# A change to a kernel

A Trainium2 kernel in raw Bass. Each change is traced through the code before it is run; then its result is given, and at the end why.

## The inputs

From the reference program:

~~~python
kernel_name = 'mk_recurrent_d2_jaxref_r8_1112e0'
~~~

The reference program's inputs, by name, type and shape:

~~~text
L0_attn_x: float32 [16, 256, 128]
L0_attn_W_qkv: float32 [384, 128]
L0_attn_W_out: float32 [128, 128]
L0_attn_b_out: float32 [128]
L0_ffn_gate_w: float32 [128, 8]
L0_ffn_w1: float32 [8, 128, 64]
L0_ffn_b1: float32 [8, 64]
L0_ffn_w2: float32 [8, 64, 128]
L0_ffn_b2: float32 [8, 128]
L1_attn_theta_K: float32 [128, 128]
L1_attn_theta_V: float32 [128, 128]
L1_attn_theta_Q: float32 [128, 128]
L1_attn_W0: float32 [128, 128]
L1_attn_b0: float32 [128]
L1_ffn_Wg: float32 [128, 8]
L1_ffn_W1: float32 [8, 128, 512]
L1_ffn_b1: float32 [8, 512]
L1_ffn_W2: float32 [8, 512, 128]
L1_ffn_b2: float32 [8, 128]
~~~

## The kernel

This version passes the check below. Parts that the changes do not touch are left out, as marked.

~~~python
from contextlib import ExitStack
import concourse.bass as bass
from concourse import mybir
F32 = mybir.dt.float32
BF16 = mybir.dt.bfloat16
I32 = mybir.dt.int32
U32 = mybir.dt.uint32
ALU = mybir.AluOpType
ACT = mybir.ActivationFunctionType
AX = mybir.AxisListType
P = 128
LN_EPS = 1e-5
ATT_EPS = 1e-6
NORM_EPS = 1e-9
LR = 0.01
RSQRT_SEED = 0x5F3759DF
EXP_FLOOR = -87.0
HUGE = float(1 << 60)
TILES = 4
LEVELS = 7
BASE = 16
FIRST = BASE.bit_length() - 1
BLOCKS = P // BASE
DIAG = BASE * (BASE + 1)
TILE_ROOM = BLOCKS * BASE * (P + 1)
NEWTON = 3
HALVES = 2
UNIT = HALVES * P
RING = 4
ROW = P + 2
COL_ID, COL_W = P, P + 1
CHOICES = 2
ENDS = ((0, 1), (1, 2), (2, 4), (4, 6), (6, 7), (7, 8))
YBUFS = 4
SLOT = P // TILES
PARTS = 3
XBUFS = 5
HALF = P // 2
GATES_LAG = 2
FIRST_IDLE = 12
IDLE = 2
WIDE = (0, 1, 6, 7)
FIRST_X = 2
ROOTS_TO = {0: 1, 1: 3, 3: 8}
ORDER = (
# ... lines 46 to 94 left out
def two_block_kernel(nc, x, W_qkv, W_out, b_out, gate_w, w1_0, b1_0, w2_0, b2_0,
                     theta_K, theta_V, theta_Q, W0, b0, Wg, W1, b1, W2, b2, out):
    seqs, seq_len, D = x.shape
    E = gate_w.shape[1]
    HID0 = E * w1_0.shape[2]
    F = W1.shape[2]
# ... lines 101 to 104 left out
    JF = F // P
    HT = E * JF
    tokens = n_tiles * P
    REGION = tokens + UNIT
    MIN_UNITS = 3
    FIRST_UNITS = 1
    FIRST_ALL = FIRST_UNITS * E
    FILLINGS = 2 + RING
    GROUP_SENDS = 16 * CHOICES * TILES
    GW = TILES * P
    RATE = 2.0 * LR / D
    x_rows = x.rearrange("s (h p) d -> p (s h) d", p=P)
    out_rows = out.rearrange("s (h p) d -> p (s h) d", p=P)
    routed = nc.dram_tensor("routed", (E * REGION, ROW), F32, kind="Internal").ap()
    results = nc.dram_tensor("results", (CHOICES * tokens + (FILLINGS + YBUFS) * UNIT, D), F32, kind="Internal").ap()
    n_room = nc.dram_tensor("n_room", (TILES, TILE_ROOM), F32, kind="Internal").ap()
    inv_room = nc.dram_tensor("inv_room", (2, TILES, TILE_ROOM), F32, kind="Internal").ap()
    def whole_rows(room):
        return room[..., 0:P * P]
    def diagonal_blocks(room):
        return (room.rearrange("t (b x) -> (t b) x", b=BLOCKS)[:, 0:BASE * P]
                .rearrange("n (r c) -> n r c", c=P)[:, :, 0:BASE])
    ctx = ExitStack()
    with ctx:
        def sb(name, shape, dt=F32):
            return ctx.enter_context(nc.sbuf_tensor(name, shape, dt))
        def banks(name):
            return ctx.enter_context(nc.psum_tensor(name, [P, 2, 512], F32))
        def sem(name):
            return ctx.enter_context(nc.semaphore(name))
        x_all = sb("x_all", [P, n_tiles, D])
        w1_all = sb("w1_all", [P, E, F])
        w2_all = sb("w2_all", [P, HT, D])
        w1_l0 = sb("w1_l0", [P, E, HID0 // E])
        w2_l0 = sb("w2_l0", [P, J0, D])
# ... lines 140 to 163 left out
        before = sb("before", [P, P], BF16)
# ... lines 165 to 188 left out
        GT = 2 * TILES
# ... lines 190 to 235 left out
        s1 = sb("s1", [P, n_tiles, D])
        ring = sb("ring", [P, RING, HALVES, ROW])
        xu = sb("xu", [P, HALVES, D])
        xuT = sb("xuT", [P, UNIT])
        h1T = sb("h1T", [P, JF, UNIT])
        yw = nat[:, 0:YBUFS * HALVES, :].rearrange("p (i a) d -> p i a d", i=YBUFS)
        yb = sb("yb", [P, HALVES, D])
        y_to = sb("y_to", [P, YBUFS, HALVES], U32)
        spare = sb("spare", [P, YBUFS, HALVES], I32)
        silu_first = sb("silu_first", [P, 1])
        y_wt = sb("y_wt", [P, HALVES])
        def mix1(first, end):
            return w1_all[:, first:end, :].rearrange("p g (t d) -> p (g t) d", d=D)
        res_lower = [w1_all[:, g, :].rearrange("p (a d) -> p a d", d=D) for g in range(groups - 1)] + [nT[0][:, :, :]]
        res_higher = [w2_all[:, g * TILES:(g + 1) * TILES, :] for g in range(groups)]
        psA, psB, psC, psD = (banks(n) for n in ("psA", "psB", "psC", "psD"))
        def rank_bank(g):
            return (psC[:, 1, GW - (TILES + 1) * E:GW] if g == groups - 1 else psA[:, 1, P:P + (TILES + 1) * E])
        def sum_ps_of(g):
            return (psD, psA, psB, psC)[(g - 1) // 2][:, (g - 1) % 2, :]
        def tiles(ps, n=TILES):
            return ps.rearrange("p (t d) -> p t d", d=P)[:, 0:n, :]
        def pairs(ps):
            return ps[:, :, :].rearrange("p b (t d) -> p b t d", t=2)
        def by_pair(m):
            return m.rearrange("p (b t) d -> p b t d", b=2)
        x_in = [sem(f"x_in{i}") for i in range(3)]
        w_nat = sem("w_nat")
        w_small = sem("w_small")
        w_gates = sem("w_gates")
        w_b2 = sem("w_b2")
        w_l0 = sem("w_l0")
        w_l1 = sem("w_l1")
        consts = sem("consts")
        ident_in = sem("ident_in")
        b2_zeroed = sem("b2_zeroed")
        b2_ready = sem("b2_ready")
        pool_order = sem("pool_order")
        prep_ps = sem("prep_ps")
        prep_sb = sem("prep_sb")
        prep_dve = sem("prep_dve")
        dve_order = sem("dve_order")
        apart = sem("apart")
        table_ready = sem("table_ready")
        fill_in = sem("fill_in")
        prefilled = sem("prefilled")
        inv_zeroed = sem("inv_zeroed")
        n_out = sem("n_out")
        n_base_in = sem("n_base_in")
        inv_out = sem("inv_out")
        inv_in = sem("inv_in")
        half_ps = sem("half_ps")
        reach_ready = sem("reach_ready")
        sum_sb = sem("sum_sb")
        lower_in = [sem(f"lower_in{g}") for g in range(groups)]
        res_in = [sem(f"res_in{g}") for g in range(groups)]
        S = {n: sem(n) for n in (
            "roots0_ready", "roots1_ready", "xn0_ready", "xt0_ps", "xt0_ready", "v0_ps", "v0_ready", "lg0_read", "k0_ps", "k0_ready", "q0_ps",
            "q0_ready", "d_ready", "th_ready", "tanh_ready", "sel0_ready", "selb_ready", "tok_ready", "weights_ready",
            "kv0_ps", "kv0_ready", "selT_ps", "selT_ready", "att_ps", "z0_ready", "s0_raw", "s0_ready",
            "hid0_ps", "hg0_ready", "y0_ps", "gg0_ready", "silu0_ready", "x1_ready", "xn1_ready",
            "xt1_ps", "xt1_ready", "res_ps", "res_ready", "lg1_read", "rank_ps", "rank_read", "slots_ready",
            "copy_sent", "rows_sent", "rows_landed",
            "kT_ps", "kT_ready", "qT_ps", "qT_ready", "n_ps", "n_ready", "qk_ps", "qk_ready",
            "cross_ps", "cross_ready", "base_ready",
            *(f"xinv{lv}_ready" for lv in range(FIRST, LEVELS - 1)),
            *(f"xinvT{lv}_ready" for lv in range(FIRST, LEVELS)),
            *(f"join{lv}_ps" for lv in range(FIRST, LEVELS)),
            *(f"p{lv}_ps" for lv in range(FIRST, LEVELS)),
            *(f"p{lv}_ready" for lv in range(FIRST, LEVELS)),
            "xt_ps",
            "u1_ps", "u1_ready", "res2_ps", "res2_ready", "u2_ps", "u2_ready", "o_ps",
            "s1_ready",
            "unit_in",
            "ring_free",
            "xu_ready", "xuT_ps", "xuT_ready",
            "hid_ps",
            "gelu_ready",
            "h1_free",
            "yb_ready",
            "yw_ready",
            *(f"y_sent{i}" for i in range(YBUFS)),
            "y_landed",
            "sum_ps", "mix_ready", "silu1_ready", "x2_ready", "x_out",
        )}
        SEEDED = {"y_landed": YBUFS, "unit_in": 1, "ring_free": RING, "h1_free": JF,
                  "gelu_ready": JF, "yw_ready": HALVES}
        def wait_on(eng, name, value):
            eng.wait_ge(S[name], value + SEEDED.get(name, 0))
        def blocks(m, lv, odd):
            return m.rearrange("p t (n a b) -> p t n a b", a=2, b=1 << lv)[:, :, :, odd, :]
        def halves(ps, lv, odd, g):
            if g in WIDE:
                return blocks(tiles(ps), lv, odd)
            return packed(ps, lv)
        def packed(ps, lv):
            return ps[:, 0:TILES * HALF].rearrange("p (t n b) -> p t n b", t=TILES, b=1 << lv)
        assert J0 == 4 and BASE == 16 and LEVELS == 7 and E == 8
        def gate_tiles(p):
            first = 0 if p < groups else TILES
            return slice(first, GT if p >= GATES_LAG else TILES)
        def first_pass(eng, work, unit_work):
            for entry in ORDER:
                g, step = entry.split(" ", 1)
                if g == "U":
                    what, *k = step.split()
                    unit_work(what, *map(int, k))
                else:
                    work(step, int(g))
        def resid_banks(g):
            return psD if g < FIRST_X else psC if g == groups - 1 else psB
        MAX_UNITS = (CHOICES * tokens) // UNIT + MIN_UNITS * E
        def unit_bounds(eng, first=0, last=E + 1):
            eng.wait_ge(table_ready, 1)
            return [eng.value_load(table[0:1, e:e + 1], min_val=FIRST_ALL, max_val=MAX_UNITS)
                    for e in range(first, last)]
        def other_units(eng, bounds, hid, out, between=lambda: None):
            for e in range(E):
                hid(bounds[e], e)
                out(bounds[e] - 1, e - 1 if e else E - 1, e)
                with eng.Fori(bounds[e] + 1, bounds[e + 1]) as u:
                    hid(u, e)
                    out(u - 1, e, e)
            between()
            out(bounds[E] - 1, E - 1, None)
        block = ctx.enter_context(nc.Block())
        @block.sync
        def _(sp):
# ... lines 364 to 386 left out
            for e in range(E):
                for n in range(MIN_UNITS):
                    at = e * REGION + n * UNIT
                    sp.dma_start(routed[at:at + UNIT, :].rearrange("(a p) d -> p a d", p=P),
                                 ring[:, n + 1 if n else e % 2, :, :]).then_inc(prefilled, 16)
            sp.sem_inc(S["unit_in"], SEEDED["unit_in"])
            def load_unit(u, row):
                wait_on(sp, "unit_in", u * 16)
                sp.sem_inc(apart, 1)
                wait_on(sp, "ring_free", u - RING + 1)
                sp.dma_start(ring[:, bass.ds(u % RING, 1), :, :].rearrange("p r a d -> p (r a) d"),
                             routed[bass.ds(row, UNIT), :].rearrange("(a p) d -> p a d", p=P)
                             ).then_inc(S["unit_in"], 16)
            def work(step, g):
                par = g % 2
                if step == "gram_n":
                    if g:
                        sp.wait_ge(n_base_in, 16 * g)
                        sp.sem_inc(apart, 1)
                    wait_on(sp, "n_ready", g + 1)
                    sp.dma_start(whole_rows(n_room).rearrange("t (p c) -> p t c", p=P), nT[par][:, :, :]
                                 ).then_inc(n_out, 16)
                elif step == "diag":
                    sp.wait_ge(n_out, 16 * (g + 1))
                    if g:
                        sp.sem_inc(apart, 1)
                        wait_on(sp, "base_ready", g)
                    sp.dma_start(n_base[:, 0:BASE * BASE].rearrange("n (r c) -> n r c", c=BASE),
                                 diagonal_blocks(n_room)).then_inc(n_base_in, 16)
                    if g == 1:
                        sp.dma_start(w1_all[:, :, :], W1.rearrange("e d f -> d e f")).then_inc(w_l1, 16)
                    elif g == 2:
                        sp.dma_start(w2_all[:, :, :], W2.rearrange("e f d -> (e f) d")
                                     .rearrange("(k p) d -> p k d", p=P)).then_inc(w_l1, 16)
                    elif g == 3:
                        sp.dma_start(b2_all[:, :, :].rearrange("p e d -> p (e d)"),
                                     b2.rearrange("(a e) d -> a (e d)", a=1).broadcast_to([P, E * D])).then_inc(w_l1, 16)
                elif step == "base":
                    if g == 0:
                        sp.wait_ge(inv_zeroed, 16)
                    else:
                        sp.wait_ge(inv_in, 16 * g)
                    sp.sem_inc(apart, 1)
                    wait_on(sp, "base_ready", g + 1)
                    for k in range(2):
                        sp.dma_start(diagonal_blocks(inv_room[k]),
                                     inv_base[:, k, 0:BASE * BASE].rearrange("n (r c) -> n r c", c=BASE)
                                     ).then_inc(inv_out, 16)
                elif step == "back":
                    sp.wait_ge(inv_out, 32 * (g + 1))
                    if g >= 2:
                        sp.sem_inc(apart, 1)
                        wait_on(sp, "u2_ps", g - 1)
                    sp.dma_start(inv[par].rearrange("p k t c -> p (k t) c"),
                                 whole_rows(inv_room).rearrange("k t (p c) -> p (k t) c", p=P)).then_inc(inv_in, 16)
# ... lines 442 to 459 left out
            for e in range(E):
                with sp.Fori(bounds[e], bounds[e + 1]) as u:
                    load_unit(u, nc.s_assert_within((u - bounds[e] + FIRST_UNITS) * UNIT + e * REGION,
                                                    e * REGION, e * REGION + tokens))
            wait_on(sp, "unit_in", bounds[E] * 16)
            sp.sem_inc(apart, 1)
            sp.sem_inc(S["unit_in"], 2 * 16)
            def load_results(c, g, to, signal):
                at = c * tokens + g * GW
                sp.dma_start(to[g], results[at:at + GW, :].rearrange("(p t) d -> p t d", t=TILES)
                             ).then_inc(signal[g], 16)
            def units_for(g, c):
                return sp.value_load(reach[0:1, 2 * g + c:2 * g + c + 1], min_val=FIRST_ALL, max_val=MAX_UNITS)
            sp.wait_ge(reach_ready, 1)
            for g in range(groups - 2):
                wait_on(sp, "y_landed", units_for(g, 0))
                sp.sem_inc(apart, 1)
                load_results(0, g, res_lower, lower_in)
            wait_on(sp, "y_landed", units_for(0, 1))
            sp.sem_inc(apart, 1)
            load_results(1, 0, res_higher, res_in)
            wait_on(sp, "y_landed", bounds[E - 1])
            sp.sem_inc(apart, 1)
            for g in range(groups - 2, groups):
                load_results(0, g, res_lower, lower_in)
            for g in range(1, groups - 1):
                wait_on(sp, "y_landed", units_for(g, 1))
                sp.sem_inc(apart, 1)
                load_results(1, g, res_higher, res_in)
            wait_on(sp, "y_landed", bounds[E])
            sp.sem_inc(apart, 1)
            load_results(1, groups - 1, res_higher, res_in)
# ... lines 492 to 497 left out
        def _(pool):
            done = [0]
            def ordered(ins):
                ins.then_inc(pool_order, 1)
                done[0] += 1
                pool.wait_ge(pool_order, done[0])
# ... lines 504 to 549 left out
            pool.affine_select(out=before[:, :], in_=before[:, :], compare_op=ALU.is_gt, fill=0.0,
                               base=0, pattern=[[1, P]], channel_multiplier=-1)
            pool.iota(spare[:, :, :], pattern=[[UNIT, YBUFS], [P, HALVES]], channel_multiplier=1,
                      base=CHOICES * tokens + FILLINGS * UNIT)
            for n in range(FILLINGS):
# ... lines 555 to 569 left out
            last.then_inc(consts, 1)
            pool.sem_inc(S["y_landed"], SEEDED["y_landed"])
            def work(step, g):
                par = g % 2
                def ready(*names):
                    for n in names:
                        wait_on(pool, n, g + 1)
                    pool.sem_inc(apart, 1)
                if step == "landed" and g:
                    pool.wait_ge(S["rows_sent"], g * GROUP_SENDS)
                    pool.sem_inc(S["rows_landed"], 1)
                elif step == "copies":
                    ready("xn1_ready")
                    pool.tensor_copy(send[par][:, 1, :, 0:D],
                                     send[par][:, 0, :, 0:D]).then_inc(S["copy_sent"], 1)
                elif step.startswith("send"):
                    t = int(step[4:])
                    if g == 0 and t == 0:
                        pool.wait_ge(prefilled, 16 * E * MIN_UNITS)
                        pool.sem_inc(apart, 1)
                    ready("copy_sent", "weights_ready", "slots_ready")
                    if t:
                        pool.wait_ge(S["rows_sent"], g * GROUP_SENDS + 16 * CHOICES * t)
                    for c in range(CHOICES):
                        pool.indirect_dma_start(
                            routed[:, :], bass.IndirectOffsetOnAxis(ap=slot[par][:, c, t:t + 1], axis=0),
                            send[par][:, c, t, :], None).then_inc(S["rows_sent"], 16)
            def send_results(u, buf):
                for a in range(HALVES):
                    wait_on(pool, "yw_ready", u * HALVES + a + 1)
                    pool.sem_inc(apart, 1)
                    pool.indirect_dma_start(
                        results[:, :], bass.IndirectOffsetOnAxis(ap=y_to[:, buf, a:a + 1], axis=0),
                        yw[:, buf, a, :], None).then_inc(S[f"y_sent{buf}"], 16)
                if not (isinstance(u, int) and u == 0):
                    pool.wait_ge(S[f"y_sent{(buf - 1) % YBUFS}"], (u - buf + (YBUFS if buf else 0)) * (16 * HALVES // YBUFS))
                    pool.sem_inc(S["y_landed"], 1)
            def unit_work(what, k=0):
                if what == "sent":
                    pool.wait_ge(S["rows_sent"], groups * GROUP_SENDS)
                    pool.sem_inc(S["rows_landed"], 1)
                elif what == "out":
                    send_results(k, k % YBUFS)
            first_pass(pool, work, unit_work)
            send_results(FIRST_ALL - 1, (FIRST_ALL - 1) % YBUFS)
            pool.wait_ge(table_ready, 1)
            rounds_end = pool.value_load(table[0:1, 2 * E + 1:2 * E + 2], min_val=FIRST_ALL,
                                         max_val=MAX_UNITS + YBUFS - 1)
            assert FIRST_ALL % YBUFS == 0
            with pool.Fori(FIRST_ALL, rounds_end, YBUFS) as u:
                for buf in range(YBUFS):
                    send_results(u + buf if buf else u, buf)
            pool.wait_ge(S[f"y_sent{YBUFS - 1}"], rounds_end * (16 * HALVES // YBUFS))
            pool.sem_inc(S["y_landed"], 1)
        def load_small(act):
            act.dma_start(b1_nat[0:HT, :], b1.rearrange("e (j p) -> (e j) p", p=P)).then_inc(w_nat, 16)
            act.dma_start(b1_nat[HT:HT + J0, :], b1_0.rearrange("e h -> (e h)")
                          .rearrange("(j p) -> j p", p=P)).then_inc(w_nat, 16)
            act.dma_start(wv_gate0[:, D:], gate_w).then_inc(w_gates, 16)
            act.dma_start(res_gate1[:, D:], Wg).then_inc(w_gates, 16)
        @block.tensor
        def _(pe):
            mm = nc.tensor.matmul
            tr = nc.tensor.transpose
            def idle_products(n, to=psC[:, 1, 0:P]):
                for _ in range(n):
                    mm(to, ident[:, :], ident[:, :], start=True, stop=True)
            pe.wait_ge(ident_in, 1)
            idle_products(FIRST_IDLE)
            pe.wait_ge(consts, 1)
            pe.wait_ge(w_nat, 16 * (8 + 2))
            for n, i in enumerate((NAT_Q, NAT_K, NAT_OUT, NAT_TK)):
                last = tr(psD[:, 0, n * P:(n + 1) * P], nat[:, i, :], ident[:, :])
            last.then_inc(prep_ps, 1)
            for n, i in enumerate((NAT_TQ, NAT_TV, NAT_W0)):
                tr(psD[:, 1, n * P:(n + 1) * P], nat[:, i, :], ident[:, :])
            tr(psD[:, 1, 3 * P:3 * P + HT + J0], b1_nat[:, :],
               ident[0:HT + J0, 0:HT + J0]).then_inc(prep_ps, 1)
            pe.sem_inc(S["h1_free"], SEEDED["h1_free"])
            def col(t):
                return slice(t * P, (t + 1) * P)
            def work(step, g):
                def ready(name, per=1, k=1):
                    wait_on(pe, name, g * per + k)
                ps_x = resid_banks(g)
                par, xT0, xT = g % 2, xnT0[g % 2], xnT1[g % XBUFS]
                if step == "idle":
                    idle_products(IDLE)
                elif step == "wv":
                    pe.wait_ge(prep_sb, 1)
                    mm(psB[:, 0, 0:P], nat[:, NAT_V, :], woutT, start=True, stop=True).then_inc(prep_ps, 1)
                elif step == "weights":
                    pe.wait_ge(prep_sb, 3)
                    mm(psC[:, 0, 0:P], nat[:, NAT_TQ, :], w0T, start=True, stop=True)
                    mm(psB[:, 1, 0:P], nat[:, NAT_TK, :], w0T, start=True, stop=True).then_inc(prep_ps, 1)
                elif step == "xt0":
                    ready("xn0_ready")
                    if g:
                        wait_on(pe, "s0_raw", g)
                    for t in range(TILES):
                        last = tr(psA[:, 0, col(t)], xn[:, t, :], ident[:, :])
                    last.then_inc(S["xt0_ps"], 1)
                elif step == "v":
                    if g == 0:
                        pe.wait_ge(w_gates, 16 * 2)
                        pe.wait_ge(prep_sb, 2)
                    ready("xt0_ready")
                    for t in range(TILES):
                        last = mm(pairs(psA)[:, t // 2, t % 2, 0:D + E], xT0[:, col(t)], wv_gate0[:, :],
                                  start=True, stop=True)
                    last.then_inc(S["v0_ps"], 1)
                elif step == "k":
                    ready("v0_ready")
# ... lines 683 to 779 left out
                elif step == "kT":
                    if g:
                        wait_on(pe, "cross_ready", g)
                    if g == groups - 1:
                        wait_on(pe, "res_ready", groups)
                        wait_on(pe, "lg1_read", groups)
                    mm(psC[:, 0, :], tkT, xT[:, :], start=True, stop=True).then_inc(S["kT_ps"], 1)
                elif step == "qT":
                    if g:
                        wait_on(pe, "qk_ready", g)
                    if g == groups - 1:
                        wait_on(pe, "rank_read", groups)
                    mm(psC[:, 1, :], tqT, xT[:, :], start=True, stop=True).then_inc(S["qT_ps"], 1)
                elif step == "gram_n":
                    ready("kT_ready")
                    for t in range(TILES):
                        last = mm(psC[:, 0, col(t)], kT[:, col(t)], kT[:, col(t)], start=True, stop=True)
                    last.then_inc(S["n_ps"], 1)
                elif step == "gram_q":
                    ready("kT_ready")
                    ready("qT_ready")
                    for t in range(TILES):
                        last = mm(psC[:, 1, col(t)], kT[:, col(t)], qT[:, col(t)], start=True, stop=True)
                    last.then_inc(S["qk_ps"], 1)
                elif step == "gram_x":
                    ready("n_ready")
                    for s in range(2):
                        a, b = col(2 * s), col(2 * s + 1)
                        mm(psC[:, 0, a], kT[:, a], kT[:, b], start=True, stop=True)
                        last = mm(psC[:, 0, b], kT[:, a], qT[:, b], start=True, stop=True)
                    last.then_inc(S["cross_ps"], 1)
                elif step == f"half{LEVELS - 1}":
# ... lines 812 to 878 left out
                    for s in range(2):
                        last = mm(psD[:, 0, col(s)], xinvT[par][:, 2 * s + 1, :], res2[:, s, :],
                                  start=True, stop=True)
                    last.then_inc(S["u2_ps"], 1)
                elif step == "out":
                    if g == 0:
                        pe.wait_ge(prep_sb, 4)
                    ready("qk_ready")
                    ready("u2_ready")
                    for t in range(TILES):
                        o = psD[:, 1, col(t)]
                        mm(o, xT[:, col(t)], m_out[:, :], start=True, stop=False)
                        if t % 2:
                            mm(o, crossT[par][:, t, :], upd[:, t - 1, :], start=False, stop=False)
                        last = mm(o, qkT[par][:, t, :], upd[:, t, :], start=False, stop=True)
                    last.then_inc(S["o_ps"], 1)
            def turn(u):
                pe.wait_ge(S["xu_ready"], u + 1)
                for a in range(HALVES):
                    last = tr(psB[:, 0, col(a)], xu[:, a, :], ident[:, :])
                last.then_inc(S["xuT_ps"], 1)
            def hid(u, e):
                pe.wait_ge(S["xuT_ready"], u + 1)
                for j in range(JF):
                    if j % 2 == 0:
                        wait_on(pe, "gelu_ready", (u - 1) * JF + j + 2)
                    last = mm(psA[:, j // 2, (j % 2) * UNIT:(j % 2 + 1) * UNIT],
                              w1_all[:, e, j * P:(j + 1) * P], xuT[:, :], start=True, stop=True)
                    if j % 2:
                        last.then_inc(S["hid_ps"], 1)
                turn(u + 1)
            def out(u, f, e):
                wait_on(pe, "yw_ready", u * HALVES)
                if e is None:
                    for a in range(HALVES):
                        for k in range(JF):
                            if a == 0:
                                wait_on(pe, "gelu_ready", u * JF + k + 1)
                            last = mm(psC[:, a, 0:D], h1T[:, k, a * P:(a + 1) * P],
                                      w2_all[:, f * JF + k, :], start=(k == 0), stop=(k == JF - 1))
                            if a == HALVES - 1:
                                last.then_inc(S["h1_free"], 1)
                        if a == 0:
                            last.then_inc(half_ps, 1)
                    return
                for k in range(JF):
                    wait_on(pe, "gelu_ready", u * JF + k + 1)
                    for a in range(HALVES):
                        last = mm(psC[:, a, 0:D], h1T[:, k, a * P:(a + 1) * P],
                                  w2_all[:, f * JF + k, :], start=(k == 0), stop=(k == JF - 1))
                    last.then_inc(S["h1_free"], 1)
            def first_out(u):
                wait_on(pe, "yw_ready", u * HALVES)
                for a in range(HALVES):
                    for k in range(JF):
                        if a == 0:
                            wait_on(pe, "gelu_ready", u * JF + k + 1)
                        last = mm(psB[:, 1, col(a)], h1T[:, k, a * P:(a + 1) * P],
                                  w2_all[:, u % E * JF + k, :], start=(k == 0), stop=(k == JF - 1))
                        if a == HALVES - 1:
                            last.then_inc(S["h1_free"], 1)
            def unit_work(what, k=0):
                if what == "first":
                    pe.wait_ge(w_l1, 16 * 3)
                    wait_on(pe, "s0_raw", groups)
                    wait_on(pe, "gg0_ready", groups)
                    wait_on(pe, "res_ready", groups - 1)
                    wait_on(pe, "lg1_read", groups - 1)
                    wait_on(pe, "rank_read", groups - 1)
                    turn(0)
                elif what == "hid":
                    load_bounds(BOUNDS_BY[k])
                    hid(k, k % E)
                elif what == "out":
                    first_out(k)
            bounds = []
            BOUNDS_BY = [min(max(2 * (k - 3), 0) + (k == FIRST_ALL - 1), E + 1) for k in range(FIRST_ALL)]
            def load_bounds(upto):
                if len(bounds) < upto:
                    bounds.extend(unit_bounds(pe, len(bounds), upto))
            first_pass(pe, work, unit_work)
            def lower(g):
                pe.wait_ge(lower_in[g], 16)
                if g == 1:
                    wait_on(pe, "s1_ready", groups)
                elif g == 5:
                    pe.wait_ge(S["xuT_ready"], bounds[E] + 1)
                elif g == 7:
                    wait_on(pe, "yw_ready", bounds[E] * HALVES)
                mm(sum_ps_of(g), ident[:, :], res_lower[g], start=True, stop=False)
            other_units(pe, bounds, hid, out, lambda: lower(1))
            for g in range(2, groups):
                lower(g)
# ... lines 972 to 975 left out
        def _(act):
            load_small(act)
            f = nc.scalar.activation
            act.sem_inc(S["gelu_ready"], SEEDED["gelu_ready"])
            def normalise(to, g, rstd, shift, first, signal):
                for t in range(TILES):
                    last = f(to[:, t, 0:D], x_all[:, g * TILES + t, :], ACT.Identity,
                             scale=rstd[:, first + t:first + t + 1], bias=shift[:, first + t:first + t + 1])
                last.then_inc(S[signal], 1)
            def work(step, g):
                par = g % 2
                def ready(name, per=1, k=1):
                    wait_on(act, name, g * per + k)
# ... lines 989 to 994 left out
                elif step == "weights":
                    f(wT[:, 4:7, :], tiles(psD[:, 1, :], 3), ACT.Copy)
                    f(b1T[:, :], psD[:, 1, 3 * P:3 * P + HT + J0], ACT.Copy).then_inc(prep_sb, 1)
                    act.wait_ge(prep_ps, 4)
                    f(m_out[:, :], psC[:, 0, 0:P], ACT.Copy).then_inc(prep_sb, 1)
                elif step == "cb0":
                    act.wait_ge(w_small, 16 * 2)
# ... lines 1002 to 1057 left out
                elif step == "kT":
                    ready("kT_ps")
                    f(kT[:, :], psC[:, 0, :], ACT.Copy).then_inc(S["kT_ready"], 1)
                elif step == "qT":
                    ready("qT_ps")
                    f(qT[:, :], psC[:, 1, :], ACT.Copy).then_inc(S["qT_ready"], 1)
                elif step == "gram_x":
                    ready("cross_ps")
                    f(crossT[par][:, 0::2, :], tiles(psC[:, 0, :])[:, 0::2, :], ACT.Copy,
                      scale=-RATE, bias=-RATE)
                    f(crossT[par][:, 1::2, :], tiles(psC[:, 0, :])[:, 1::2, :], ACT.Copy,
                      bias=1.0).then_inc(S["cross_ready"], 1)
                elif step == f"half{LEVELS - 1}":
# ... lines 1071 to 1097 left out
            def turned(u):
                act.wait_ge(S["xuT_ps"], u + 1)
                f(xuT[:, :], psB[:, 0, 0:UNIT], ACT.Copy).then_inc(S["xuT_ready"], 1)
            def gelus(u, e):
                for j in range(JF):
                    n = e * JF + j
                    if j % 2 == 0:
                        act.wait_ge(S["hid_ps"], u * (JF // 2) + j // 2 + 1)
                    wait_on(act, "h1_free", (u - 1) * JF + j + 1)
                    f(h1T[:, j, :], psA[:, j // 2, (j % 2) * UNIT:(j % 2 + 1) * UNIT], ACT.Gelu,
                      bias=b1T[:, n:n + 1]).then_inc(S["gelu_ready"], 1)
            def out(u, f, e):
                if e is not None:
                    gelus(u + 1, e)
            def unit_work(what, k=0):
                if what == "first":
                    turned(0)
                elif what == "hid":
                    turned(k + 1)
                elif what == "gelu":
                    gelus(0, 0)
                elif what == "out":
                    gelus(k + 1, (k + 1) % E)
                    if k > FIRST_ALL // 2 - 1:
                        bounds.extend(unit_bounds(act, len(bounds), len(bounds) + (E + 1) // 3))
            bounds = []
            first_pass(act, work, unit_work)
            other_units(act, bounds, lambda u, e: turned(u + 1), out)
            f(silu_first[:, :], b1T[:, 0:1], ACT.Silu)
            act.wait_ge(sum_sb, 1)
# ... lines 1128 to 1132 left out
        def _(dve):
            v = nc.vector
            counted = [0]
            def link(ins):
                ins.then_inc(dve_order, 1)
                counted[0] += 1
                dve.wait_ge(dve_order, counted[0])
            def wait_apart(value, *signals):
                for s in signals:
                    dve.wait_ge(S[s], value)
                dve.sem_inc(apart, 1)
            def weight_products():
                dve.wait_ge(prep_ps, 4)
                dve.wait_ge(prep_sb, 3)
                dve.sem_inc(apart, 1)
                v.tensor_tensor(res_gate1[:, 0:D], tvT, psB[:, 1, 0:P], ALU.subtract).then_inc(prep_dve, 1)
                dve.wait_ge(prep_dve, 1)
                v.tensor_scalar(res_gate1[:, 0:D], res_gate1[:, 0:D], RATE, None, ALU.mult).then_inc(prep_dve, 1)
                dve.sem_inc(S["ring_free"], SEEDED["ring_free"])
                dve.sem_inc(S["yw_ready"], SEEDED["yw_ready"])
                v.tensor_copy(filled[:, :], region0[:, :]).then_inc(prep_dve, 1)
                dve.wait_ge(prep_dve, 3)
            def split_b2():
# ... lines 1156 to 1164 left out
                link(v.tensor_copy(b2_part[2][:, :], b2_rest[:, :]))
                link(v.tensor_scalar(b2_sum[:, :], b2_part[0][:, :], part_of[:, 0:1], None, ALU.mult))
                for k in (1, 2):
                    link(v.tensor_scalar(b2_rest[:, :], b2_part[k][:, :], part_of[:, k:k + 1], None, ALU.mult))
                    link(v.tensor_tensor(b2_sum[:, :], b2_sum[:, :], b2_rest[:, :], ALU.add))
                for t in range(TILES):
# ... lines 1171 to 1173 left out
            def moments(stats, mv, first, n, x_first):
                for t in range(n):
                    last = v.bn_stats(stats[:, first + t, :], x_all[:, x_first + t:x_first + t + 1, :])
                link(last)
                for t in range(n):
                    last = v.bn_aggr(mv[:, first + t, :], stats[:, first + t, :])
                link(last)
            def inverse_roots(rstd, shift, mv, first, n, signal):
                ts = slice(first, first + n)
                r, a, ve, sd = rstd[:, ts], nt_a[:, 0:n], var_e[:, 0:n], seed[:, 0:n]
                link(v.tensor_scalar(ve, mv[:, ts, 1], LN_EPS, None, ALU.add))
                link(v.tensor_scalar(sd, ve.bitcast(I32), 1, None, ALU.logical_shift_right))
                link(v.tensor_scalar(r.bitcast(I32), sd, -1.0, float(RSQRT_SEED), ALU.mult, ALU.add))
                for _ in range(NEWTON):
                    link(v.scalar_tensor_tensor(a, r, -0.5, r, ALU.mult, ALU.mult))
                    link(v.tensor_tensor(a, a, ve, ALU.mult))
                    link(v.scalar_tensor_tensor(r, a, 1.5, r, ALU.add, ALU.mult))
                v.scalar_tensor_tensor(shift[:, ts], mv[:, ts, 0], -1.0, r, ALU.mult,
                                       ALU.mult).then_inc(S[signal], 1)
            def shifted(lg, ts, signal):
                m = max_lg[:, ts]
                link(v.tensor_reduce(m, lg, AX.X, ALU.max))
                v.tensor_tensor(by_pair(d_lg[:, ts, :]), lg,
                                by_pair(m.unsqueeze(2)).broadcast_to([P, 2, 2, E]),
                                ALU.subtract).then_inc(S[signal], 1)
            def within(m, size, row, col, rows, cols):
                at = row * BASE + col
                return (m.rearrange("n (i x) -> n i x", x=size * (BASE + 1))[:, :, at:at + rows * BASE]
                        .rearrange("n i (r c) -> n i r c", c=BASE)[:, :, :, 0:cols])
# ... lines 1203 to 1229 left out
            def work(step, g):
                par = g % 2
                group = slice(g * TILES, (g + 1) * TILES)
                def ready(name, per=1, k=1):
                    wait_on(dve, name, g * per + k)
                def four(m):
                    return m.unsqueeze(1).broadcast_to([P, TILES, P])
                def odd_mask(lv):
                    return blocks(four(mask_lv[:, lv - FIRST, :].bitcast(I32)), lv, 1)
                def gates_of(m):
                    return m[:, gate_tiles(g)]
                def each(m, n=E):
                    return m.unsqueeze(2).broadcast_to([P, m.shape[1], n])
                def twice(m):
                    return m.unsqueeze(1).broadcast_to([P, CHOICES, *m.shape[1:]])
                if step == "stats":
                    if g in (1, 3):
# ... lines 1247 to 1259 left out
                elif step == "floor":
# ... lines 1261 to 1264 left out
                    d = gates_of(d_lg)
                    v.tensor_scalar(d, d, EXP_FLOOR, None, ALU.max).then_inc(S["d_ready"], 1)
                elif step == "sel":
                    ready("d_ready")
# ... lines 1269 to 1324 left out
                elif step == "att":
                    ready("att_ps")
                    link(v.tensor_scalar(z0[:, :].rearrange("p (b t) -> p b t", b=2), pairs(psA)[:, :, :, D],
                                         ATT_EPS, None, ALU.add))
                    v.reciprocal(z0[:, :], z0[:, :]).then_inc(S["z0_ready"], 1)
                elif step == "bias0":
# ... lines 1331 to 1381 left out
                elif step == "gram_n":
                    if g == 0:
                        dve.wait_ge(consts, 3)
                    ready("n_ps")
                    v.scalar_tensor_tensor(nT[par][:, :, :], tiles(psC[:, 0, :]), 1.0, four(mask_n[:, :]),
                                           ALU.add, ALU.mult).then_inc(S["n_ready"], 1)
                elif step == "base":
# ... lines 1389 to 1393 left out
                elif step == "gram_q":
                    ready("qk_ps")
                    v.scalar_tensor_tensor(qkT[par][:, :, :], tiles(psC[:, 1, :]), 1.0, four(mask_q[:, :]),
                                           ALU.add, ALU.mult).then_inc(S["qk_ready"], 1)
                elif step.startswith("join") and int(step[4:]) < LEVELS - 1:
# ... lines 1399 to 1416 left out
            def make_table():
                link(v.tensor_tensor(cnt_f[:, :], filled[0:1, :], region0[0:1, :], ALU.subtract))
                link(v.tensor_scalar(cnt_i[:, :], cnt_f[:, :], float(UNIT - 1), None, ALU.add))
                link(v.tensor_scalar(units_i[:, :], cnt_i[:, :], UNIT.bit_length() - 1, None,
                                     ALU.logical_shift_right))
                link(v.tensor_scalar(cnt_f[:, :], units_i[:, :], float(MIN_UNITS), -float(FIRST_UNITS), ALU.max,
                                     ALU.add))
                link(v.memset(bound_f[:, 0:1], float(FIRST_ALL)))
                for e in range(E):
                    link(v.tensor_tensor(bound_f[:, e + 1:e + 2], bound_f[:, e:e + 1],
                                         cnt_f[:, e:e + 1], ALU.add))
                link(v.tensor_scalar(units_i[:, 0:1], bound_f[:, E:E + 1], float(YBUFS - 1), None, ALU.add))
                v.tensor_scalar(table[:, 2 * E + 1:2 * E + 2], units_i[:, 0:1], YBUFS.bit_length() - 1,
                                YBUFS.bit_length() - 1, ALU.logical_shift_right, ALU.logical_shift_left)
                v.tensor_copy(table[:, E + 1:2 * E + 1], filled[0:1, :])
                v.tensor_copy(table[:, 0:E + 1], bound_f[:, :]).then_inc(table_ready, 1)
                def per_group(m):
                    return m.unsqueeze(1).broadcast_to([1, groups - 1, 2])
                link(v.tensor_tensor(reach_f[:, :, :], held[:, :, :], per_group(region0[0:1, E - 2:E]), ALU.subtract))
                link(v.tensor_scalar(held_i[:, :, :], reach_f[:, :, :], float(UNIT - 1), None, ALU.add))
                link(v.tensor_scalar(held_i[:, :, :], held_i[:, :, :], UNIT.bit_length() - 1, None,
                                     ALU.logical_shift_right))
                link(v.tensor_scalar(reach_f[:, :, :], held_i[:, :, :], float(FIRST_UNITS), -float(FIRST_UNITS),
                                     ALU.max, ALU.add))
                v.tensor_tensor(reach[:, :].rearrange("a (p e) -> a p e", e=2), reach_f[:, :, :],
                                per_group(bound_f[:, E - 2:E]), ALU.add).then_inc(reach_ready, 1)
            def take(u):
                wait_on(dve, "unit_in", u * 16 + 16)
                v.tensor_scalar(xu[:, :, :],
                                ring[:, bass.ds(u % RING, 1), :, 0:D].rearrange("p r a d -> p (r a) d"),
                                1.0, None, ALU.mult).then_inc(S["xu_ready"], 1)
            def take_ahead(u):
                dve.wait_ge(S["xuT_ps"], u + 2)
                take(u + 2)
            def results_of(u, f, ps, by_halves=False):
                wait_on(dve, "yw_ready", u * HALVES)
                wait_on(dve, "y_landed", u - YBUFS + 1)
                at = ring[:, bass.ds(u % RING, 1), :, :]
                mine = bass.ds(u % YBUFS, 1)
                v.tensor_scalar(y_to[:, mine, :].rearrange("p r a -> p (r a)").unsqueeze(2),
                                at[:, :, :, COL_ID:COL_ID + 1].bitcast(I32)
                                .rearrange("p r a d -> p (r a) d"), 0.0, None, ALU.add)
                v.tensor_scalar(y_wt[:, :].unsqueeze(2), at[:, :, :, COL_W:COL_W + 1]
                                .rearrange("p r a d -> p (r a) d"), 1.0, None,
                                ALU.mult).then_inc(S["ring_free"], 1)
                wait_on(dve, "ring_free", u + 1)
                for a in range(HALVES):
                    last = v.tensor_scalar(yb[:, a, :], b2_all[:, f, :], y_wt[:, a:a + 1], None, ALU.mult)
                last.then_inc(S["yb_ready"], 1)
                wait_on(dve, "yb_ready", u + 1)
                for a in range(HALVES):
                    if a == 0 and by_halves:
                        dve.wait_ge(half_ps, 1)
                    else:
                        wait_on(dve, "h1_free", (u + 1) * JF)
                    v.scalar_tensor_tensor(yw[:, mine, a, :], ps[:, a:a + 1, :], y_wt[:, a:a + 1], yb[:, a:a + 1, :],
                                           ALU.mult, ALU.add).then_inc(S["yw_ready"], 1)
            def unit_work(what, k=0):
                if what == "first":
                    take(0)
                    dve.wait_ge(S["xuT_ps"], 1)
                    take(1)
                elif what == "hid":
                    take_ahead(k)
                elif what == "out":
                    results_of(k, k % E, tiles(psB[:, 1, :], HALVES))
                    if k > FIRST_ALL // 2 - 1:
                        bounds.extend(unit_bounds(dve, len(bounds), len(bounds) + (E + 1) // 3))
            bounds = []
            first_pass(dve, work, unit_work)
            other_units(dve, bounds, lambda u, e: take_ahead(u),
                        lambda u, f, e: results_of(u, f, psC[:, :, 0:D], e is None))
            def spare_places():
                wait_on(dve, "yw_ready", bounds[E] * HALVES)
                for n in range(YBUFS - 1):
                    wait_on(dve, "y_landed", bounds[E] + n - YBUFS + 1)
                    mine = bass.ds((bounds[E] + n) % YBUFS, 1)
                    v.tensor_scalar(y_to[:, mine, :].rearrange("p r a -> p (r a)").unsqueeze(2),
                                    spare[:, mine, :].rearrange("p r a -> p (r a)").unsqueeze(2), 0.0, None,
                                    ALU.add).then_inc(S["yw_ready"], HALVES)
            dve.wait_ge(lower_in[0], 16)
            dve.wait_ge(res_in[0], 16)
            v.tensor_tensor(mix1(0, 1), mix1(0, 1), res_higher[0], ALU.add).then_inc(sum_sb, 1)
            def finish(first, end):
                ts = slice(first * TILES, end * TILES)
                m = mix1(first, end)
                dve.wait_ge(S["silu1_ready"], end)
                v.tensor_tensor(m, s1[:, ts, :], m, ALU.mult).then_inc(S["mix_ready"], end - first)
                dve.wait_ge(S["mix_ready"], end)
                v.tensor_tensor(x_all[:, ts, :], x_all[:, ts, :], m, ALU.add).then_inc(S["x2_ready"], end - first)
            dve.wait_ge(S["s1_ready"], groups)
            for first, end in ENDS:
                finish(first, end)
                if first == 0:
                    spare_places()
_INS = ['L0_attn_x', 'L0_attn_W_qkv', 'L0_attn_W_out', 'L0_attn_b_out', 'L0_ffn_gate_w', 'L0_ffn_w1',
        'L0_ffn_b1', 'L0_ffn_w2', 'L0_ffn_b2', 'L1_attn_theta_K', 'L1_attn_theta_V',
        'L1_attn_theta_Q', 'L1_attn_W0', 'L1_attn_b0', 'L1_ffn_Wg', 'L1_ffn_W1', 'L1_ffn_b1',
        'L1_ffn_W2', 'L1_ffn_b2']
_OUTS = [((16, 256, 128), 'float32')]
def kernel(**inputs):
    import numpy as _np
    import concourse.bacc as _bacc
    from concourse import mybir as _mybir
    from concourse.bass_utils import run_bass_kernel_spmd as _run
    nc = _bacc.Bacc("TRN2", target_bir_lowering=False, num_devices=1)
    arrays, args = {}, []
    for name in _INS:
        a = _np.ascontiguousarray(inputs[name])
        arrays[f"in_{name}_dram"] = a
        args.append(nc.dram_tensor(f"in_{name}_dram", a.shape, _mybir.dt.from_np(a.dtype), kind="ExternalInput").ap())
    for i, (shape, dtype) in enumerate(_OUTS):
        dt = _mybir.dt.from_np(_np.dtype(dtype))
        args.append(nc.dram_tensor(f"out_{i}_dram", shape, dt, kind="ExternalOutput").ap())
    two_block_kernel(nc, *args)
    r = _run(nc, [arrays], core_ids=[0])
    got = tuple(r.results[0][f"out_{i}_dram"] for i in range(len(_OUTS)))
    return got[0]
~~~

## The check

Each version is built for the chip and then run in the instruction-level simulator with its race detector on. The run must end, and the outputs must be finite and agree with the reference within bounds. A version can fail by a data race, a semaphore race, a deadlock, NaN or inf, wrong values, a read of memory that it has not written, or a refusal by the build. The simulator fills memory that was never written with NaN and refuses most reads of bytes that still belong to an earlier tile.

## Change 1, to the kernel above

~~~diff
--- before.py
+++ after.py
@@ -284,7 +284,6 @@
         n_base_in = sem("n_base_in")
         inv_out = sem("inv_out")
         inv_in = sem("inv_in")
-        half_ps = sem("half_ps")
         reach_ready = sem("reach_ready")
         sum_sb = sem("sum_sb")
         lower_in = [sem(f"lower_in{g}") for g in range(groups)]
@@ -316,9 +315,10 @@
             "yw_ready",
             *(f"y_sent{i}" for i in range(YBUFS)),
             "y_landed",
+            "half_ps",
             "sum_ps", "mix_ready", "silu1_ready", "x2_ready", "x_out",
         )}
-        SEEDED = {"y_landed": YBUFS, "unit_in": 1, "ring_free": RING, "h1_free": JF,
+        SEEDED = {"half_ps": FIRST_ALL, "y_landed": YBUFS, "unit_in": 1, "ring_free": RING, "h1_free": JF,
                   "gelu_ready": JF, "yw_ready": HALVES}
         def wait_on(eng, name, value):
             eng.wait_ge(S[name], value + SEEDED.get(name, 0))
@@ -646,6 +646,7 @@
             tr(psD[:, 1, 3 * P:3 * P + HT + J0], b1_nat[:, :],
                ident[0:HT + J0, 0:HT + J0]).then_inc(prep_ps, 1)
             pe.sem_inc(S["h1_free"], SEEDED["h1_free"])
+            pe.sem_inc(S["half_ps"], SEEDED["half_ps"])
             def col(t):
                 return slice(t * P, (t + 1) * P)
             def work(step, g):
@@ -909,24 +910,16 @@
                 turn(u + 1)
             def out(u, f, e):
                 wait_on(pe, "yw_ready", u * HALVES)
-                if e is None:
-                    for a in range(HALVES):
-                        for k in range(JF):
-                            if a == 0:
-                                wait_on(pe, "gelu_ready", u * JF + k + 1)
-                            last = mm(psC[:, a, 0:D], h1T[:, k, a * P:(a + 1) * P],
-                                      w2_all[:, f * JF + k, :], start=(k == 0), stop=(k == JF - 1))
-                            if a == HALVES - 1:
-                                last.then_inc(S["h1_free"], 1)
+                for a in range(HALVES):
+                    for k in range(JF):
                         if a == 0:
-                            last.then_inc(half_ps, 1)
-                    return
-                for k in range(JF):
-                    wait_on(pe, "gelu_ready", u * JF + k + 1)
-                    for a in range(HALVES):
+                            wait_on(pe, "gelu_ready", u * JF + k + 1)
                         last = mm(psC[:, a, 0:D], h1T[:, k, a * P:(a + 1) * P],
                                   w2_all[:, f * JF + k, :], start=(k == 0), stop=(k == JF - 1))
-                    last.then_inc(S["h1_free"], 1)
+                        if a == HALVES - 1:
+                            last.then_inc(S["h1_free"], 1)
+                    if a == 0:
+                        last.then_inc(S["half_ps"], 1)
             def first_out(u):
                 wait_on(pe, "yw_ready", u * HALVES)
                 for a in range(HALVES):
@@ -1466,7 +1459,7 @@
                 wait_on(dve, "yb_ready", u + 1)
                 for a in range(HALVES):
                     if a == 0 and by_halves:
-                        dve.wait_ge(half_ps, 1)
+                        wait_on(dve, "half_ps", u + 1 - FIRST_ALL)
                     else:
                         wait_on(dve, "h1_free", (u + 1) * JF)
                     v.scalar_tensor_tensor(yw[:, mine, a, :], ps[:, a:a + 1, :], y_wt[:, a:a + 1], yb[:, a:a + 1, :],
@@ -1485,7 +1478,7 @@
             bounds = []
             first_pass(dve, work, unit_work)
             other_units(dve, bounds, lambda u, e: take_ahead(u),
-                        lambda u, f, e: results_of(u, f, psC[:, :, 0:D], e is None))
+                        lambda u, f, e: results_of(u, f, psC[:, :, 0:D], True))
             def spare_places():
                 wait_on(dve, "yw_ready", bounds[E] * HALVES)
                 for n in range(YBUFS - 1):
~~~

### Trace

1. The hunks in order.
   - Hunk 1 removes the plain semaphore `half_ps`.
   - Hunk 2 adds `"half_ps"` to the `S` names, and `SEEDED["half_ps"] = FIRST_ALL`. With `FIRST_UNITS = 1` and `E == 8` (asserted), that is 8.
   - Hunk 3 makes PE execute `pe.sem_inc(S["half_ps"], 8)` once, beside the `h1_free` seed.
   - Hunk 4 rewrites PE `out`. Every unit now runs all k for a = 0 into `psC[:, 0, 0:D]`, then all k for a = 1 into `psC[:, 1, 0:D]`. `half_ps` gets +1 on the last a = 0 matmul, and `h1_free` gets +1 on each a = 1 matmul.
   - Hunk 5 changes the DVE wait in `results_of` from `half_ps >= 1` to `wait_on(dve, "half_ps", u + 1 - FIRST_ALL)`.
   - Hunk 6 passes `by_halves=True` for every unit of `other_units`.

2. Names and leftovers. Both printed uses of the bare name `half_ps` are replaced with `S["half_ps"]` or `wait_on`. One semaphore moves from one list to another, so the number of semaphores stays the same. Omitted lines could hold another use, but nothing printed suggests one.

3. PSUM layout. `banks` allocates `[P, 2, 512]` in F32, so each second index is 2 KiB, one bank. Half a = 0 lies in psC bank 0 and half a = 1 in bank 1. Can DVE read bank 0 while PE writes bank 1? The Trainium skill's PSUM page confines the collision to one bank and quadrant, so different banks are clean. The overlap is legal provided the bank 0 read really follows the bank 0 matmuls.

4. Accumulation. Each half starts with `start=(k == 0)` and ends with `stop=(k == JF - 1)`, in its own bank. The new loop order runs one group after the other, and the clear of one bank does not touch the other. The sums are unchanged.

5. `h1T` release. `h1_free` used to rise after both halves of each k. Now it rises on the a = 1 matmul of each k, when both reads of `h1T[:, k]` have been issued. The PSUM page says matmuls complete in program order, so the a = 0 reads are finished by then. There are still JF increments per unit. ACT `gelus(u + 1)` waits for `u * JF + j + 1` plus the seed, and gets it.

6. Could the later release make a cycle? PE `out(u)` waits for all of `gelu_ready` of unit u. Those GELUs need `hid_ps` of unit u, issued in the earlier `hid(u)`, and `h1_free` of unit u - 1, from the earlier out. None of them depends on `out(u)`, so no cycle forms here.

7. Which unit is the first to use `out` rather than `first_out`? `other_units` begins with `hid(bounds[0], 0)` and then `out(bounds[0] - 1, E - 1, 0)`. `make_table` sets `bound_f[:, 0:1]` to `FIRST_ALL` = 8, so the first call has u = 7. Cross-check through the omitted `ORDER`: in DVE `unit_work`, the "out" branch adds `(E + 1) // 3` = 3 bounds for each k above 3. `other_units` needs 9 bounds, which fits k = 4, 5, 6. Pool likewise calls `send_results(FIRST_ALL - 1, ...)` after `first_pass`. The first pass therefore produces results for units 0 to 6, and unit 7 belongs to `other_units`.

8. Values of `half_ps`. `first_out` never increments it.
   - After the seed: 8.
   - After the a = 0 half of unit 7: 9.
   - After unit 8: 10.
   - After unit u: u + 2.

   On the DVE side, `wait_on` adds the seed back: `u + 1 - 8 + 8` = u + 1.
   - Unit 7 waits for 8, which the seed alone already gives.
   - Unit 8 waits for 9, which unit 7's half gives.
   - A middle unit such as 20 waits for 21, reached after unit 19.
   - The last unit, `bounds[E] - 1`, waits for `bounds[E]`, which the half of the unit before it gives.

   The wait is one unit short on every trip.

9. Does another wait on DVE order the a = 0 read for unit 7? Before it, `results_of(7)` waits on `yw_ready` at 14 plus seed, which counts DVE's own writes of units 0 to 6. It waits on `y_landed` for 4 plus seed, meaning results already sent. `ring_free` and `yb_ready` are also raised by DVE. `wait_on(dve, "h1_free", (u + 1) * JF)` stands in the `else` branch, so it now runs only for a = 1, after the a = 0 read has been issued.

10. Does `take_ahead` close it? For u = 8 it waits for `xuT_ps >= 10`, raised by `turn(9)` at the end of PE `hid(8)`. PE issues `hid(8)` before `out(7)`, so this precedes the matmuls in question. `unit_in` comes from a load on SP and says nothing about psC.

11. Follow it through. PE finishes `turn(9)`, then starts `out(7)` on psC bank 0 once the GELUs of unit 7 are there. DVE, after `take_ahead(8)`, does its small operations and issues `v.scalar_tensor_tensor(yw[:, mine, a, :], ps[:, a:a + 1, :], ...)` with a = 0. That read and PE's writes to `psC[:, 0, 0:D]` have no edge from write to read. The reverse edge is missing too: `out(7)` waits for `yw_ready` of units up to 6 only, and the read belongs to unit 7. The accesses are unordered on the same bank and quadrants. For unit 8 and later, the half of the preceding unit is likewise no proof for the current one.

12. Other classes. psC bank 0 holds earlier data from `kT`, `gram_n` and `gram_x`, so the read is not of unwritten memory. `half_ps` is raised by PE alone, and unit 7's value 8 comes only from the seed, which the `h1_free`-style early `sem_inc` places long before. No ambiguous increment is visible. All counts still rise, so nothing hangs. Wrong values could also follow from stale partial sums, but the unordered pair itself comes first.

13. Forecast: the race detector should report the DVE read of `psC[:, 0, 0:D]` for unit 7 against PE's matmuls into that bank. The wait on `half_ps` is one unit short against a first `out` at u = 7, and no other wait covers the a = 0 half. Wrong values rank second.

Verdict before the run: it fails with a data race (chance of passing: 3 in 100).

### Result

The version failed with a data race.

~~~text
PsumBankConflict: PSUM bank conflict (core 0): DVE READ(psC) and the earlier PE WRITE(psC) both use PSUM bank 4, partitions 0-31, and nothing orders them: the earlier instruction is PE instruction #1259 and engine DVE is only synchronized with PE instructions through #1255.
Prior Instruction I-3567 :  PE Matmult wait:S[gelu_ready]>=R[PE_tmp_3541] out=[dt.float32@psC_set:[[1024, 128], [1, 128]]] in=[dt.float32@w2_all_set+3968:[[4096, 128], [1, 128]], dt.float32@h1T_set+768:[[1024, 128], [1, 128]]] start_tensor_calc=False stop_tensor_calc=True tile_size=(128, 128) tile_position=(0, 0)  update:S[half_ps]++1
Current Instruction I-7719 : DVE TensorScalarPtr out=[dt.float32@nat_set:R[DVE_tmp_7717][[1024, 128], [1, 128]]] in=[dt.float32@psC_set:[[1024, 128], [1, 128]], dt.float32@y_wt_set:[[2, 128], [1, 1]], dt.float32@yb_set:[[256, 128], [1, 128]]] op0=AluOpType.mult reverse0=False op1=AluOpType.add reverse1=False apply_transpose=False is_tensor_scalar_addr=False is_scalar_tensor_tensor=True is_tensor_tensor_scan=False negate_second_output=False  update:S[yw_ready]++1
~~~

## Trying a fix

Steps 7 to 9 found this fault. PE instruction #1259 is the `psC` matmul at `w2_all_set+3968`, tile 31, so `f` = 7 and `k` = 3: the last a = 0 product of unit 7. The reading I-7719 waited for 8, the seed alone; DVE knows PE only through #1255. The wait must ask for one more.

~~~diff
--- before.py
+++ after.py
@@ -1460,5 +1460,5 @@
                 for a in range(HALVES):
                     if a == 0 and by_halves:
-                        wait_on(dve, "half_ps", u + 1 - FIRST_ALL)
+                        wait_on(dve, "half_ps", u + 2 - FIRST_ALL)
                     else:
                         wait_on(dve, "h1_free", (u + 1) * JF)
~~~

With the seed of 8, the wait becomes u + 2: 9 for unit 7, exactly what its last a = 0 matmul brings, and likewise for every later unit. A higher count could hang, but PE raises `half_ps` before it needs that unit's `yw_ready`, so no cycle appears. All increments come from PE in order, and bank 1 still waits on `h1_free`. Trouble hidden by the first fault is the remaining, small risk. Chance of passing: 93 in 100.

The patched version passed the check.

The pass confirms that the wait was one count short, and that the new loop order and `h1_free` release hold in the simulator; the patched version was not run on a chip. It cures the fault: the a = 0 read waits for its own unit's increment, and no more. Nothing of the change is given up, since the bank 0 read may still overlap the a = 1 matmuls in bank 1. No other place needs mending.

## Why change 1 failed

The deciding rule is on the Trainium skill's PSUM page: a TensorE write and a VectorE read in one bank and quadrant must be ordered by a semaphore. It follows that a count puts the read after the write only if the count cannot be reached before the write has completed. Before the change `h1_free` covered both halves of every unit but the last, whose a = 0 half had the unseeded `half_ps`. The page records a hardware error and wrong data for colliding accesses, so the fault could do harm on a chip too.

The trace in hindsight. The forecast was right. Step 8 decided it, and steps 9 and 10 rightly found no other cover. The first result settles that the `psC` pair is unordered and that it is met first. The second place given to wrong values is not shown by any run; they would come from the same early read, which the patched version orders.

To carry over. When a counting semaphore is seeded to match a unit index, work out the count before and after the first unit that really increments it. Where the wait guards data which that unit produces and no other wait orders it, check that the seed alone cannot meet the first wait, remembering that `wait_on` adds the seed back. A wait for a free buffer may rightly be met by its seed.
